# A change to a kernel

A Trainium2 kernel in raw Bass. Each change is traced through the code before it is run; then its result is given, and at the end why.

## The inputs

The reference program's inputs, by name, type and shape:

~~~text
x: float32 [128, 64, 1024]
itok_B_0_7: int32 [128]
itok_B_2182_4065: int32 [128]
itok_B_78_3631: int32 [128]
_lenS: int32 [128]
L0_cond_W_sess: float32 [8, 64, 128]
L0_cond_b_sess: float32 [8, 128]
L0_cond_W2: float32 [128, 64]
L0_cond_b2: float32 [64]
L1_cond_log_dt: float32 [64]
L1_cond_C: float32 [64, 64, 2]
L1_cond_log_A_real: float32 [64, 64]
L1_cond_A_imag: float32 [64, 64]
L1_cond_D: float32 [64]
~~~

## The kernel

This version passes the check below. Parts that the changes do not touch are left out, as marked.

~~~python
import math
from contextlib import ExitStack
import concourse.bass as bass
from concourse import mybir
ALU = mybir.AluOpType
ACT = mybir.ActivationFunctionType
AX_X = mybir.AxisListType.X
F32 = mybir.dt.float32
F16 = mybir.dt.float16
I32 = mybir.dt.int32
P = 128
SCALE = 256.0
UNSCALE = 1.0 / (SCALE * SCALE)
MAGIC = 12582912.0
TWO_PI_PARTS = (6.28125, 0.0019353071795864769)
LN2_PARTS = (0.693359375, -2.12194440054691e-04)
PI_BELOW = 3.1415925
LOWEST = -87.0
TWICE_SIN_HALF = (1.0176144365843791e-08, -3.095157979216937e-06, 0.0005208156304236139, -0.04166664486098041,
                  0.999999995696675)
COS_HALF = (-2.543995175047166e-10, 9.671914653951473e-08, -2.1700562699592253e-05, 0.0026041647592272,
            -0.12499999838779512, 0.9999999997790227)
# ... lines 23 to 39 left out
):
    B, H, T = x.shape
    S, _, HID = W_sess.shape
    N = A_imag.shape[1]
    assert B == P and HID == P and 2 * H == P and 2 * N == P
    HALF = T // 2
    PAIRS = B // 2
    NB = T // P
    CHUNK = 256
    CHUNKS = T // CHUNK
    PER = CHUNK // P
    TA = TB = 16
    BASES = (1, 4, 16, 64, 256)
    assert TA * TB == CHUNK and HALF == 512 and CHUNKS == 4 and PER == 2
    KROW = CHUNK + P
    S_SCALE = 16.0
    C_SCALE = SCALE * SCALE / S_SCALE
    x1_dram = nc.dram_tensor("x1_scratch", (H, B, T), F32).ap()
    k_dram = nc.dram_tensor("k_bounce", (H, CHUNK), F32).ap()
    k_scratch = nc.dram_tensor("k_halves", (2, H, KROW), F16)
    halves_dram = k_scratch.ap()
    NX = 8
    NW = 12
    XS = 12
    XO = XS - NX
    NS = 4
    NT = 4
    KG = 4
    HG = H // KG
    AHEAD = 3
    with ExitStack() as ctx:
        def sb(name, shape, dt):
            return ctx.enter_context(nc.sbuf_tensor(name, shape, dt))
        def sem(name):
            return ctx.enter_context(nc.semaphore(name))
        psum = ctx.enter_context(nc.psum_tensor("psum", [P, 8, HALF], F32))
# ... lines 76 to 98 left out
        zeros16 = sb("zeros16", [H, P], F16)
# ... lines 100 to 111 left out
        pow_c = sb("pow_c", [P, 4, 4, H], F32)
        pow_s = sb("pow_s", [P, 4, 4, H], F32)
# ... lines 114 to 118 left out
        outer = sb("outer", [P, H, TA], F32)
# ... lines 120 to 133 left out
        xt = sb("xt", [P, XS, T], F32)
# ... lines 135 to 162 left out
        s_bias = sem("s_bias")
# ... lines 164 to 173 left out
        s_parC = sem("s_parC")
# ... lines 175 to 190 left out
        o_ready = sem("o_ready")
        x1_ready = sem("x1_ready")
        t_loaded = [sem(f"t_loaded{n}") for n in range(NT)]
        c_loaded = [sem(f"c_loaded{n}") for n in range(NX)]
        out_stored = [sem(f"out_stored{n}") for n in range(NX)]
        c_last = sem("c_last")
        turned = sem("turned")
        u_hi_done = sem("u_hi_done")
# ... lines 199 to 207 left out
        in_split = sem("in_split")
        out_hi_done = sem("out_hi_done")
        out_split = sem("out_split")
        turn_made = sem("turn_made")
        state_made = sem("state_made")
        state_hi_done = sem("state_hi_done")
        state_split = sem("state_split")
        act_passed = sem("act_passed")
        pool_passed = sem("pool_passed")
        dve_passed = sem("dve_passed")
        tmp_done = sem("tmp_done")
        def hid_banks(s, j):
            at = 2 * (s % 2) if j == 0 else 4
            return psum[:, at:at + 2, :]
        mlp_banks = psum[:, 6:8, :]
        def flat(banks):
            return banks.rearrange("p a n -> p (a n)")
        def turn_bank(q):
            return psum[:, q, :]
        def y_bank(h, half):
            return psum[:, 2 + 2 * (h % 2) + half, :]
        def state_bank(c):
            at = 0 if c < 2 else B
            return psum[:, 6 if c == 0 else 7, at:at + B]
        in_bank = psum[:, 6, 0:CHUNK]
        mask = iota_t[:]
        small_col = {}
        def sm(name):
            if name not in small_col:
                small_col[name] = len(small_col)
            return small[:, small_col[name], :]
        kpsum = psum[:, 6, 0:HG * TB].rearrange("p (h b) -> p h b", b=TB)
        TRIG_PAIR = 8
        K_PAIR = 48
        SPLIT_PAIR = 56
        TOEP_PAIR = 59
        SHARE_PAIR = 40
        CSTEPS = H // NX
        EARLY = 2
        def parts_of(h):
            return 5 if h == 0 else 6 if h < EARLY else 2 if h < PARTED else 1
        PARTED = 5
        def by_dve(p):
            return p >= SHARE_PAIR and p % 2 == 1
        def act_halves(p):
            return p + 1 if p < SHARE_PAIR else SHARE_PAIR + (p - SHARE_PAIR) // 2 + 1
        def dve_halves(p):
            return (p - SHARE_PAIR) // 2 + 1
        def stored(p):
            return x1_stored[p % XS], 32 * (p // XS + 1)
        def load_rows(queue, h, begin, end):
            queue.dma_start(xt[begin:end, XO + h, :], x1_dram[h, begin:end, :]).then_inc(c_loaded[h], 16)
        block = ctx.enter_context(nc.Block())
        @block.sync
        def _(sp):
            for n, src in enumerate((channel_counts, session_ids, seq_lens)):
                sp.dma_start(ids_i[:, n, :], src.rearrange("(a b) -> a b", a=1)).then_inc(s_ids, 16)
            def load_x(p):
                sp.dma_start(xt[:, p % XS, :], x[2 * p:2 * p + 2].rearrange("b c t -> (b c) t")).then_inc(x_loaded[p % XS], 16)
            def store_x1(p):
                for j in range(2):
                    sp.dma_start(x1_dram[:, 2 * p + j:2 * p + j + 1, :].rearrange("c b t -> (c b) t"),
                                 xt[j * H:(j + 1) * H, p % XS, :]).then_inc(x1_stored[p % XS], 16)
            w_flat = w_tab[:].rearrange("p s h d -> p (s h d)")
            def offsets(at, n):
                _, values = nc.values_load_multi_w_load_instructions(
                    w_offset[0:1, 1, at:at + n], engines=[mybir.EngineType.SP],
                    min_val=0, max_val=(S - 1) * 2 * HID,
                    skip_runtime_bounds_check_because="w_offset is clamped to the table where it is made")
                return values
            def load_w(p, at):
                sp.dma_start(w_second[H:P, p % NW, :, :].rearrange("p h d -> p (h d)"),
                             w_flat[:, bass.ds(at, 2 * HID)]).then_inc(w_loaded[p % NW], 16)
            def stage1():
                for p in range(PAIRS):
                    if p % NX == 1 and p + NW - 1 < PAIRS:
                        at = offsets(p + NW - 1, min(NX, PAIRS - (p + NW - 1)))
                    if p == TRIG_PAIR:
                        store_zeros()
                    if p == K_PAIR + 2:
                        store_turned()
                    if p == K_PAIR + 4:
                        load_turned()
                    sp.wait_ge(x1_ready, 2 * p + 2)
                    if PAIRS - 4 <= p < PAIRS - 2:
                        for h in range(EARLY):
                            copy_rows(h, p)
                    store_x1(p)
                    q = p + XS - 2
                    if p >= 2 and q < PAIRS:
                        sp.wait_ge(*stored(q - XS))
                        load_x(q)
                    if p >= 1 and p + NW - 1 < PAIRS:
                        load_w(p + NW - 1, at[(p - 1) % NX])
                    if p == SPLIT_PAIR + 1:
                        store_kernel()
                    if TOEP_PAIR <= p < TOEP_PAIR + 2:
                        if p == TOEP_PAIR:
                            sp.wait_ge(s_kstored, 64)
                        load_toeplitz(p - TOEP_PAIR, p - TOEP_PAIR)
                    if p == PAIRS - 3:
                        for n in range(PAIRS - NX, PAIRS - 4):
                            sp.wait_ge(*stored(n))
                        for h in range(EARLY):
                            load_rows(sp, h, 2 * (PAIRS - NX), 2 * (PAIRS - 4))
                    if p == PAIRS - 1:
                        for h in range(EARLY + 1, PARTED):
                            load_rows(sp, h, 0, 2 * (PAIRS - NX))
            def store_turned():
                sp.wait_ge(s_kraw, 1)
                for g in range(KG):
                    sp.dma_start(k_dram[g * HG:(g + 1) * HG].rearrange("h (a b) -> a h b", b=TB),
                                 k_raw[g * 32:g * 32 + TA]).then_inc(s_kbounce, 16)
            def load_turned():
                sp.wait_ge(s_kbounce, 16 * KG)
                sp.dma_start(k_rows[:], k_dram).then_inc(s_krow, 16)
            def store_kernel():
                sp.wait_ge(s_ksplit, 1)
                for half, src in enumerate((k_hi, k_lo)):
                    sp.dma_start(halves_dram[half, :, 0:CHUNK], src[:]).then_inc(s_kstored, 16)
            def store_zeros():
                sp.wait_ge(s_zeros, 1)
                for half in range(2):
                    sp.dma_start(halves_dram[half, :, CHUNK:KROW], zeros16[:]).then_inc(s_kstored, 16)
            def load_toeplitz(h, slot):
                row = halves_dram[:, bass.ds(h, 1), :]
                sp.dma_start(toep[:, slot % NT, :, :], bass.AP(k_scratch, row.offset, [[1, P], [H * KROW, 2], [1, CHUNK]])
                             ).then_inc(t_loaded[slot % NT], 16)
            def copy_rows(h, p):
                sp.dma_start(xt[2 * p:2 * p + 2, XO + h, :], xt[h:H + h + 1:H, p % XS, :]).then_inc(c_loaded[h], 16)
            load_x(0)
            for ap, src in ((par[:, 0:N], log_A_real), (par[:, N:2 * N], A_imag),
                            (par[:, 2 * N:4 * N], C.rearrange("h n z -> h (n z)")), (ex[:, 0, :], log_dt.partition_broadcast(P))):
                sp.dma_start(ap, src).then_inc(s_par, 16)
            load_x(1)
            sp.wait_ge(s_offset, 1)
            at = offsets(0, NX)
            load_x(2)
            sp.dma_start(w2_sb[:], W2).then_inc(s_small, 16)
            sp.wait_ge(s_wsplit, 1)
            load_w(0, at[0])
            for j in range(2):
                sp.dma_start(b2_col[j * H:(j + 1) * H, :], b2.rearrange("(s a) -> s a", a=1)).then_inc(s_small, 16)
            load_w(1, at[1])
            sp.dma_start(d_col[:], D.rearrange("(s a) -> s a", a=1)).then_inc(s_small, 16)
            load_w(2, at[2])
            for p in range(3, NX):
                load_x(p)
                load_w(p, at[p])
            sp.dma_start(len_i[:], conv_lens.rearrange("(b a) -> b a", a=1)).then_inc(s_lens, 16)
            at = offsets(NX, NW - NX)
            for p in range(NX, NW):
                load_x(p)
                load_w(p, at[p - NX])
            stage1()
            def load_channel(h, slot):
                sp.dma_start(xt[:, XO + slot, :], x1_dram[bass.ds(h, 1)].rearrange("a b t -> (a b) t")).then_inc(c_loaded[slot], 16)
            def store_out(h, slot):
                sp.dma_start(out[:, bass.ds(h, 1), :].rearrange("b a t -> (b a) t"), xt[:, XO + slot, :]).then_inc(out_stored[slot], 16)
            def stage2_step(i, first, last):
                for s in range(NX):
                    h = i * NX + s
                    if last and s == NX - 1:
                        for half in range(2):
                            sp.wait_ge(out_ready, 2 * h + 1 + half)
                            cols = slice(half * HALF, (half + 1) * HALF)
                            sp.dma_start(out[:, h, cols], xt[:, XO + s, cols]).then_inc(out_stored[s], 16)
                    else:
                        sp.wait_ge(out_ready, 2 * h + 2)
                        store_out(h, s)
                    if not (last and s > 0) and not (first and s == 0):
                        nxt = (s + NX - 1) % NX
                        sp.wait_ge(out_stored[nxt], 16 * (i + (1 if s > 0 else 0)))
                        load_channel(h + NX - 1, nxt)
                    if not (last and s + NT >= NX):
                        load_toeplitz(h + NT, s)
            for p in range(PAIRS - 4, PAIRS):
                sp.wait_ge(*stored(p))
            for h in range(EARLY, PARTED):
                load_rows(sp, h, 2 * (PAIRS - NX), 2 * PAIRS)
            for h in range(PARTED, NX):
                load_channel(h, h)
                if h - PARTED < NT - 2:
                    load_toeplitz(h - PARTED + 2, h - PARTED + 2)
            stage2_step(0, True, False)
            with sp.Fori(1, CSTEPS - 1) as i:
                stage2_step(i, False, False)
            stage2_step(CSTEPS - 1, False, True)
            for s in range(NX):
                sp.wait_ge(out_stored[s], 16 * (CSTEPS + (1 if s == NX - 1 else 0)))
        @block.gpsimd
        def _(pool):
            nc.gpsimd.iota(iota_t[:], pattern=[[1, T]], base=0, channel_multiplier=0,
                           allow_small_or_imprecise_dtypes=True).then_inc(s_iota, 1)
            for n, base in enumerate(BASES):
                nc.gpsimd.memset(times[:, n:n + 1], float(base)).then_inc(s_iota, 1)
            nc.gpsimd.iota(part_index[:], pattern=[[0, 1]], base=0, channel_multiplier=1,
                           allow_small_or_imprecise_dtypes=True).then_inc(s_iota, 1)
            nc.gpsimd.memset(ident[:], 0.0).then_inc(s_ident0, 1)
            pool.wait_ge(s_ident0, 1)
            nc.gpsimd.affine_select(out=ident[:], in_=ident[:], compare_op=ALU.not_equal, fill=1.0, base=0,
                                    pattern=[[-1, P]], channel_multiplier=1).then_inc(s_ident, 1)
            done = [0]
            def link(ins):
                done[0] += 1
                ins.then_inc(s_pool, 1)
                pool.wait_ge(s_pool, done[0])
            mul = lambda o, a, b: nc.gpsimd.tensor_tensor(o, a, b, ALU.mult)
            add = lambda o, a, b: nc.gpsimd.tensor_tensor(o, a, b, ALU.add)
            sub = lambda o, a, b: nc.gpsimd.tensor_tensor(o, a, b, ALU.subtract)
            line = lambda o, a, m, c: nc.gpsimd.tensor_scalar(o, a, m, c, ALU.mult, ALU.add)
            shifted = lambda o, a, c, m: nc.gpsimd.tensor_scalar(o, a, c, m, ALU.add, ALU.mult)
            scaled = lambda o, a, m: nc.gpsimd.tensor_scalar(o, a, m, 1.0, ALU.mult, ALU.mult)
            pool.wait_ge(s_parC, 1)
            pool.wait_ge(s_par, 64)
            link(scaled(ex[:, 1, :], parT[:, 0, :], 1.0))
# ... lines 424 to 446 left out
            def over_times(v):
                return (v.unsqueeze(1).to_broadcast([P, 5, H]), times[:].unsqueeze(2).to_broadcast([P, 5, H]))
# ... lines 449 to 456 left out
            def polynomial(o, a, factors):
                link(line(o, a, factors[0], factors[1]))
                for c in factors[2:]:
                    link(mul(o, o, a))
                    link(shifted(o, o, c, 1.0))
# ... lines 462 to 470 left out
            for part in LN2_PARTS:
                link(scaled(turns, tab_k[:], -part))
                link(add(tab_re[:], tab_re[:], turns))
            polynomial(turns, tab_re[:], [1.0 / math.factorial(n) for n in range(7, -1, -1)])
            link(shifted(tab_re[:].bitcast(I32), tab_k[:], 127.0, float(1 << 23)))
            link(mul(tab_re[:], turns, tab_re[:]))
            scaled(ident2[:], ident[:, 0:N], 1.0)
            nc.gpsimd.memset(pow_c[:, :, 3, :], 1.0)
            link(nc.gpsimd.memset(pow_s[:, :, 3, :], 0.0))
            link(add(ident2[:], ident2[:], ident[:, N:P]))
            scaled(sm("sin"), tab_im[:, 0, :], 1.0)
            link(mul(tab_c[:], tab_c[:], tab_c[:]))
            link(scaled(sm("sin2"), tab_c[:, 0, :], 0.25))
            mul(tab_im[:], tab_im[:], tab_re[:])
            link(line(tab_c[:], tab_c[:], -0.5, 1.0))
            link(mul(tab_c[:], tab_c[:], tab_re[:]))
            one_c, one_s = tab_c[:, 0:4, :], tab_im[:, 0:4, :]
            scaled(pow_c[:, :, 2, :], one_c, 1.0)
            link(scaled(pow_s[:, :, 2, :], one_s, 1.0))
            for k in (1, 0):
                less_c, less_s = pow_c[:, :, k + 1, :], pow_s[:, :, k + 1, :]
                mul(pow_c[:, :, k, :], less_c, one_c)
                mul(pow_t[:], less_s, one_s)
                link(mul(pow_s[:, :, k, :], less_s, one_c))
                link(sub(pow_c[:, :, k, :], pow_c[:, :, k, :], pow_t[:]))
                link(mul(pow_t[:], less_c, one_s))
                link(add(pow_s[:, :, k, :], pow_s[:, :, k, :], pow_t[:]))
            def spread(dst_c, dst_s, base):
                shape = [P, H // 4, 4, 4]
                quarters = [slice(q * (H // 4), (q + 1) * (H // 4)) for q in range(4)]
                by_low = lambda t, hs: t[:, base, :, hs].rearrange("p k h -> p h k").unsqueeze(2).to_broadcast(shape)
                by_high = lambda t, hs: t[:, base + 1, :, hs].rearrange("p k h -> p h k").unsqueeze(3).to_broadcast(shape)
                split = lambda t, hs: t[:, hs].rearrange("p h (x y) -> p h x y", y=4)
                for a, b, dst, join in ((pow_c, pow_s, dst_c, sub), (pow_s, pow_c, dst_s, add)):
                    for hs in quarters:
                        mul(split(dst, hs), by_low(a, hs), by_high(pow_c, hs))
                        ins = mul(split(outer, hs), by_low(b, hs), by_high(pow_s, hs))
                    link(ins)
                    for hs in quarters:
                        ins = join(dst[:, hs], dst[:, hs], outer[:, hs])
                    link(ins)
            def in_quarters(op, *operands):
                for q in range(4):
                    ins = op(*(v[:, q * (H // 4):(q + 1) * (H // 4)] for v in operands))
                return ins
            def by_halves(dst, top, bottom, sign):
                link(in_quarters(lambda o, a: scaled(o, a, 1.0), dst[0:N], top[0:N]))
                link(in_quarters(lambda o, a: scaled(o, a, sign), dst[N:P], bottom[N:P]))
            spread(near_c[:, :, 1:], near_s[:, :, 1:], 0)
            scaled(near_c[:, :, 0], tab_c[:, 2, :], 1.0)
            link(scaled(near_s[:, :, 0], tab_im[:, 2, :], 1.0))
            by_halves(emat[:], near_c[:, :, 1:], near_s[:, :, 1:], 1.0)
            spread(far_c[:], far_s[:], 2)
# ... lines 524 to 529 left out
            sub(sm("er"), sm("er"), sm("sin2"))
            link(scaled(sm("ei"), sm("ei"), 0.5))
            scaled(sm("inv"), sm("inv"), 4.0)
            mul(sm("zr"), sm("er"), sm("a_re"))
            mul(sm("zr2"), sm("ei"), a_im)
# ... lines 535 to 585 left out
            def make_tables(i, s, first):
# ... lines 587 to 589 left out
                def near(t):
                    row = t[:, bass.ds(h, 1), 0:TB]
                    return bass.AP(row.tensor, row.offset, [row.ap[0], [1, 2], [0, TA], [1, TB]])
# ... lines 593 to 611 left out
                mul(turn_tab[:, at].rearrange("p f (k n) -> p (f k) n", n=N),
                    turn_hl[:, bass.ds(h, 1)].rearrange("p a f k -> p (a f k)").unsqueeze(2).to_broadcast([P, 4, N]),
                    ident2[:].unsqueeze(1).to_broadcast([P, 4, N])).then_inc(turn_made, 1)
                pool.wait_ge(gen_made, h + 1)
                pool.sem_inc(pool_passed, 1)
                scaled(out_tab[:, at, 0, :], gen[:, at, 0, :], C_SCALE).then_inc(out_hi_done, 1)
            for s in range(NX):
                make_tables(0, s, True)
# ... lines 620 to 623 left out
        def _(act):
            act.dma_start(ws_raw[:], W_sess.rearrange("s c d -> c s d")).then_inc(s_wraw, 16)
            act.dma_start(bs_sb[:], b_sess).then_inc(s_bs, 16)
            def split_hi(p):
                act.wait_ge(x_loaded[p % XS], 16 * (p // XS + 1))
                if p >= NS:
                    act.wait_ge(h_ready, p - NS + 1)
                act.sem_inc(act_passed, 1)
                nc.scalar.activation(xs[:, p % NS, 0, :], xt[:, p % XS, :], ACT.Copy,
                                     scale=channel_scale[:, p:p + 1]).then_inc(hi_by_act, 1)
            def evacuate_kernel():
                act.wait_ge(s_kmm, 1)
                nc.scalar.activation(k_raw[:], kpsum, ACT.Copy).then_inc(s_kraw, 1)
            def stage1(begin, end):
                for p in range(begin, end):
                    act.wait_ge(h_ready, p + 1)
                    if p >= 2:
                        act.wait_ge(o_ready, 2 * p - 2)
                    for j in (1, 0):
                        act.sem_inc(act_passed, 1)
                        nc.scalar.activation(hid[:, p % 2, j, :], flat(hid_banks(p, j)), ACT.Gelu,
                                             bias=bias_all[:, 2 * p + j:2 * p + j + 1],
                                             scale=UNSCALE).then_inc(gelu_done, 1)
                        if p == K_PAIR and j == 1:
                            evacuate_kernel()
                    if p + AHEAD < PAIRS and not by_dve(p + AHEAD):
                        split_hi(p + AHEAD)
                    if p == PAIRS - 4:
                        for n in range(PAIRS - XS, PAIRS - NX):
                            act.wait_ge(*stored(n))
                    if PAIRS - 4 <= p < PAIRS - 4 + EARLY + 1:
                        load_rows(act, p - (PAIRS - 4), 0, 2 * (PAIRS - NX))
            def copy_last_rows():
                for p in (PAIRS - 2, PAIRS - 1):
                    act.wait_ge(x1_ready, 2 * p + 2)
                    for h in range(EARLY):
                        done = c_last if h == 0 and p == PAIRS - 1 else c_loaded[h]
                        act.dma_start(xt[2 * p:2 * p + 2, XO + h, :], xt[h:H + h + 1:H, p % XS, :]).then_inc(done, 16)
            act.wait_ge(s_zeros, 1)
            nc.scalar.activation(warm[:], zeros16[:, 0:1], ACT.Gelu)
            act.wait_ge(s_wraw, 16)
            nc.scalar.activation(w_tab[:, :, 0, :], ws_raw[:], ACT.Copy, scale=SCALE).then_inc(s_whi, 1)
            act.wait_ge(s_scale, 1)
            for p in range(AHEAD):
                split_hi(p)
            act.wait_ge(s_bias, 1)
            stage1(0, TRIG_PAIR)
            act.wait_ge(s_re, 1)
            nc.scalar.activation(sm("t_step"), sm("re"), ACT.Tanh, scale=0.5).then_inc(s_trig, 1)
            stage1(TRIG_PAIR, PAIRS)
            copy_last_rows()
            def split_u(i, s, q):
                h = i * NX + s
                act.wait_ge(turned, 2 * h + q + 1)
                act.sem_inc(act_passed, 1)
                nc.scalar.activation(u_hi[:, s % 2, q * (NB // 2):(q + 1) * (NB // 2), :].rearrange("p k b -> p (k b)"),
                                     turn_bank(q), ACT.Copy, scale=SCALE).then_inc(u_hi_done, 1)
            def split_in(i, s):
                h = i * NX + s
                act.wait_ge(gen_turned, h + 1)
                nc.scalar.activation(in_tab[:, s % 2, 0].rearrange("p k m -> p (k m)"), in_bank, ACT.Copy,
                                     scale=SCALE).then_inc(in_hi_done, 1)
            def split_state(h, s, c):
                act.wait_ge(state_made, 3 * h + c + 1)
                nc.scalar.activation(state[:, s % 2, c, 0, :], state_bank(c), ACT.Copy,
                                     scale=S_SCALE * UNSCALE).then_inc(state_hi_done, 1)
            def unscale(h, s, half):
                act.wait_ge(conv_done, 2 * h + 2 - half)
                nc.scalar.activation(y_bank(s, half), y_bank(s, half), ACT.Copy, scale=UNSCALE).then_inc(y_scaled, 1)
            def step2(i, first, last):
# ... lines 694 to 718 left out
        def _(dve):
            chain = [0]
            def link(ins):
                chain[0] += 1
                ins.then_inc(s_chain, 1)
                dve.wait_ge(s_chain, chain[0])
            V = nc.vector
            V.memset(zeros16[:], 0.0).then_inc(s_zeros, 1)
            V.memset(ones_row[:], 1.0).then_inc(s_ones, 1)
            dve.wait_ge(s_iota, 7)
# ... lines 729 to 750 left out
            def spread_parameters():
                dve.wait_ge(s_par, 64)
                c_parts = par[:, 2 * N:4 * N].rearrange("h (n z) -> h n z", z=2)
                for k, v in enumerate((par[:, 0:N], par[:, N:2 * N], c_parts[:, :, 0], c_parts[:, :, 1])):
                    ins = V.tensor_copy(par2[:, k], v.unsqueeze(1).to_broadcast([H, 2, N]))
                ins.then_inc(s_par2, 1)
            def take_parameters():
                dve.wait_ge(s_parT, 1)
                V.tensor_copy(parT[:], psum[:, 6, 0:4 * H].rearrange("p (k h) -> p k h", k=4)).then_inc(s_parC, 1)
            def find_shortest():
                link(V.tensor_reduce(seq_min[:, 0:1], ids_f[:, 2, :], AX_X, ALU.min))
                link(V.tensor_copy(seq_min_i[:], seq_min[:, 0:1]))
            def reciprocals():
                dve.wait_ge(s_abs2, 1)
                dve.wait_ge(s_trig, 1)
                link(V.tensor_scalar(sm("one_minus_t"), sm("t_step"), -1.0, 1.0, ALU.mult, ALU.add))
                V.reciprocal(sm("inv"), sm("abs2"))
                V.reciprocal(sm("inv_t"), sm("one_minus_t")).then_inc(s_inv, 1)
            def split_hi(p):
                dve.wait_ge(h_ready, p - NS + 1)
                dve.wait_ge(x_loaded[p % XS], 16 * (p // XS + 1))
                dve.sem_inc(dve_passed, 1)
                V.tensor_scalar(xs[:, p % NS, 0, :], xt[:, p % XS, :], channel_scale[:, p:p + 1], None,
                                ALU.mult).then_inc(hi_by_dve, 1)
            def split_lo(p):
                if by_dve(p):
                    dve.wait_ge(hi_by_dve, dve_halves(p))
                else:
                    dve.wait_ge(hi_by_act, act_halves(p))
                V.scalar_tensor_tensor(out=xs[:, p % NS, 1, :], in0=xt[:, p % XS, :],
                                       scalar=channel_scale[:, p:p + 1], in1=xs[:, p % NS, 0, :],
                                       op0=ALU.mult, op1=ALU.subtract).then_inc(x_split, 1)
            def add_mlp(p, masked):
                s = p % XS
                if not masked:
                    for half in range(2):
                        cols = slice(half * HALF, (half + 1) * HALF)
                        dve.wait_ge(o_ready, 2 * p + half + 1)
                        V.scalar_tensor_tensor(out=xt[:, s, cols], in0=mlp_banks[:, half, :], scalar=b2_col[:, 0:1],
                                               in1=xt[:, s, cols], op0=ALU.add, op1=ALU.add).then_inc(x1_ready, 1)
                    return
                dve.wait_ge(o_ready, 2 * p + 2)
                if p > 0:
                    dve.wait_ge(x1_ready, 2 * p)
                dve.sem_inc(dve_passed, 1)
                V.tensor_scalar(tmp[:], flat(mlp_banks), b2_col[:, 0:1], None, ALU.add).then_inc(tmp_done, 1)
                dve.wait_ge(tmp_done, 2 * p + 1)
                V.scalar_tensor_tensor(out=tmp[:], in0=iota_t[:], scalar=seq_pair[:, p:p + 1],
                                       in1=tmp[:], op0=ALU.is_lt, op1=ALU.mult).then_inc(tmp_done, 1)
                dve.wait_ge(tmp_done, 2 * p + 2)
                V.tensor_tensor(xt[:, s, :], xt[:, s, :], tmp[:], ALU.add).then_inc(x1_ready, 2)
            def stage1(masked):
                for p in range(PAIRS):
                    if p == TRIG_PAIR:
                        reciprocals()
                    if p + AHEAD < PAIRS:
                        if by_dve(p + AHEAD):
                            split_hi(p + AHEAD)
                        split_lo(p + AHEAD)
                    add_mlp(p, masked)
            def split_u(i, s, q):
                h = i * NX + s
                blocks = slice(q * (NB // 2), (q + 1) * (NB // 2))
                dve.wait_ge(u_hi_done, 2 * h + q + 1)
                V.scalar_tensor_tensor(out=u_lo[:, s % 2, blocks, :].rearrange("p k b -> p (k b)"),
                                       in0=turn_bank(q), scalar=SCALE,
                                       in1=u_hi[:, s % 2, blocks, :].rearrange("p k b -> p (k b)"),
                                       op0=ALU.mult, op1=ALU.subtract).then_inc(u_split, 1)
            def split_in(i, s):
                h = i * NX + s
                dve.wait_ge(in_hi_done, h + 1)
                V.scalar_tensor_tensor(out=in_tab[:, s % 2, 1].rearrange("p k m -> p (k m)"), in0=in_bank, scalar=SCALE,
                                       in1=in_tab[:, s % 2, 0].rearrange("p k m -> p (k m)"),
                                       op0=ALU.mult, op1=ALU.subtract).then_inc(in_split, 1)
            def split_out(i, s):
                h = i * NX + s
                dve.wait_ge(out_hi_done, h + 1)
                dve.sem_inc(dve_passed, 1)
                V.scalar_tensor_tensor(out=out_tab[:, s % 2, 1, :], in0=gen[:, s % 2, 0, :], scalar=C_SCALE,
                                       in1=out_tab[:, s % 2, 0, :], op0=ALU.mult, op1=ALU.subtract).then_inc(out_split, 1)
            def split_state(h, s, c):
                dve.wait_ge(state_hi_done, 3 * h + c + 1)
                V.scalar_tensor_tensor(out=state[:, s % 2, c, 1, :], in0=state_bank(c), scalar=S_SCALE * UNSCALE,
                                       in1=state[:, s % 2, c, 0, :], op0=ALU.mult, op1=ALU.subtract).then_inc(state_split, 1)
            def finish(h, s, half):
                dve.wait_ge(y_scaled, 2 * h + 2 - half)
                dve.sem_inc(dve_passed, 1)
                y = y_bank(s, half)
                backwards = bass.AP(y.tensor, y.offset + HALF - 1, [y.ap[0], [-1, HALF]])
                cols = slice((1 - half) * HALF, (2 - half) * HALF)
                V.copy_predicated(xt[:, XO + s % NX, cols], mask[:, cols].bitcast(I32), backwards).then_inc(out_ready, 1)
            def step2(i, first, last):
                for s in range(NX):
# ... lines 844 to 849 left out
                    if first and s == 1:
                        dve.wait_ge(c_last, 16)
                    if begun:
                        finish(h - 1, s - 1, 1)
# ... lines 854 to 861 left out
            def stage2():
                dve.wait_ge(s_lens, 16)
                link(V.tensor_copy(len_f[:], len_i[:]))
                dve.wait_ge(x1_ready, 2 * PAIRS)
                split_u(0, 0, 0)
                split_in(0, 0)
# ... lines 868 to 871 left out
                with dve.Fori(1, CSTEPS - 1) as i:
                    step2(i, False, False)
                step2(CSTEPS - 1, False, True)
                for half in (1, 0):
                    finish(H - 1, NX - 1, half)
            spread_parameters()
            split_lo(0)
            dve.wait_ge(s_biasmm, 1)
            V.tensor_copy(bias_all[:], psum[:, 7, 0:B]).then_inc(s_bias, 1)
            take_parameters()
            find_shortest()
# ... lines 883 to 887 left out
            shortest = dve.value_load(seq_min_i[0:1, 0:1])
            before = chain[0]
            with dve.If(shortest >= T):
                stage1(False)
                stage2()
            chain[0] = before
            with dve.Else():
                stage1(True)
                stage2()
        @block.tensor
        def _(pe):
            M = nc.tensor.matmul
            def keep_busy(n):
                for _ in range(n):
                    M(psum[:, 0, 0:P], zeros16[:], zeros16[:], start=True, stop=True)
            pe.wait_ge(s_zeros, 1)
            keep_busy(8)
            pe.wait_ge(s_ones, 1)
            pe.wait_ge(s_idsf, 1)
            M(psum[:, 3, 0:3 * B], ones_row[:], ids_f[:].rearrange("a n b -> a (n b)"), start=True, stop=True).then_inc(s_idsmm, 1)
            keep_busy(16)
            pe.wait_ge(s_bs, 16)
            pe.wait_ge(s_onehot, 1)
            M(psum[:, 7, 0:B], bs_sb[:], onehot[:], start=True, stop=True).then_inc(s_biasmm, 1)
            def turn_parameters():
                pe.wait_ge(s_par2, 1)
                pe.wait_ge(s_ident, 1)
                for k in range(4):
                    ins = nc.tensor.transpose(psum[:, 6, k * H:(k + 1) * H], par2[:, k].rearrange("h a n -> h (a n)"),
                                              ident[0:H, 0:H])
                ins.then_inc(s_parT, 1)
            w_flat = w_tab[:].rearrange("p s h d -> p (s h d)")
            def offsets(i):
                _, values = nc.values_load_multi_w_load_instructions(
                    w_offset[0:1, 0, bass.ds(i * NX, NX)], engines=[mybir.EngineType.PE],
                    min_val=0, max_val=(S - 1) * 2 * HID,
                    skip_runtime_bounds_check_because="w_offset is clamped to the table where it is made")
                return values
            def hidden(p, at):
                pe.wait_ge(w_loaded[p % NW], 16 * (p // NW + 1))
                pe.wait_ge(x_split, p + 1)
                if p > 0:
                    pe.wait_ge(gelu_done, 2 * p - 1)
                for bank in range(2):
                    cols = slice(bank * HALF, (bank + 1) * HALF)
                    for n, (weight, half) in enumerate(((0, 0), (0, 1), (1, 0))):
                        M(hid_banks(p, 0)[:, bank, :], w_flat[:, bass.ds(at + weight * HID, HID)],
                          xs[0:H, p % NS, half, cols], start=n == 0, stop=n == 2)
                        ins = M(hid_banks(p, 1)[:, bank, :], w_second[H:P, p % NW, weight, :],
                                xs[H:P, p % NS, half, cols], start=n == 0, stop=n == 2)
                ins.then_inc(h_ready, 1)
            def output(p):
                pe.wait_ge(gelu_done, 2 * p + 2)
                for bank in range(2):
                    if p > 0:
                        pe.wait_ge(x1_ready, 2 * p - 1 + bank)
                    for j in range(2):
                        ins = M(mlp_banks[j * H:(j + 1) * H, bank, :], w2_sb[:],
                                hid[:, p % 2, j, bank * HALF:(bank + 1) * HALF], start=True, stop=True)
                    ins.then_inc(o_ready, 1)
            def kernel_products():
                pe.wait_ge(s_gmat, 1)
                pe.wait_ge(x1_ready, 2 * K_PAIR - 2)
                for n in range(HG):
                    for g in range(KG):
                        h = g * HG + n
                        ins = M(kpsum[g * 32:g * 32 + TA, n, :], far_u[:, h, 0, :], emat[:, h, :], start=True, stop=True)
                ins.then_inc(s_kmm, 1)
            def stage1():
                for p in range(PAIRS):
                    if p % NX == 0:
                        at = offsets(p // NX)
                    hidden(p, at[p % NX])
                    if p == 1:
                        pe.wait_ge(s_small, 64)
                        pe.wait_ge(s_parC, 1)
                    if p == K_PAIR:
                        kernel_products()
                        pe.wait_ge(s_kraw, 1)
                    if p > 0:
                        output(p - 1)
                output(PAIRS - 1)
            turn_parameters()
            keep_busy(16)
            pe.wait_ge(s_offset, 1)
            pe.wait_ge(s_wsplit, 1)
            stage1()
            def turn(i, s, q, first):
                h = i * NX + s
                if q == 0:
                    pe.wait_ge(c_loaded[s], 16 * (i + parts_of(s)))
                if not (first and s == 0):
                    pe.wait_ge(u_split, 2 * h - 1 + q)
                for b in range(NB // 2):
                    k = q * (NB // 2) + b
                    ins = nc.tensor.transpose(turn_bank(q)[:, b * P:(b + 1) * P], xt[:, XO + s, k * P:(k + 1) * P], ident[:])
                ins.then_inc(turned, 1)
            def turn_first(q):
                rows = 2 * (PAIRS - 1)
                if q == 0:
                    pe.wait_ge(c_loaded[0], 16 * parts_of(0))
                for b in range(NB // 2):
                    k = q * (NB // 2) + b
                    block = slice(k * P, (k + 1) * P)
                    nc.tensor.transpose(turn_bank(q)[:, b * P:b * P + rows], xt[0:rows, XO, block], ident[0:rows, 0:rows])
                    ins = M(turn_bank(q)[:, b * P + rows:(b + 1) * P], xt[:, (PAIRS - 1) % XS, block], ident[:, 0:H + 1:H],
                            start=True, stop=True)
                ins.then_inc(turned, 1)
            def turn_gen(i, s):
                h = i * NX + s
                pe.wait_ge(gen_made, h + 1)
                for b in range(PER):
                    ins = nc.tensor.transpose(in_bank[:, b * P:(b + 1) * P], gen[:, s % 2, 1, b * P:(b + 1) * P], ident[:])
                ins.then_inc(gen_turned, 1)
            TERMS = ((0, 0), (0, 1), (1, 0))
# ... lines 1003 to 1023 left out
            def chunk_of_y(s, c):
                at = CHUNK * (1 - c % 2)
                return y_bank(s, 1 - c // 2)[:, at:at + CHUNK]
            def own(i, s, first):
                h = i * NX + s
                pe.wait_ge(t_loaded[s % NT], 16 * (i * (NX // NT) + s // NT + 1))
                if not (first and s < 2):
                    pe.wait_ge(out_ready, 2 * h - 2)
                for c in range(CHUNKS):
                    y = chunk_of_y(s, c)
                    for b in range(PER):
                        for n, (half, u) in enumerate(TERMS):
                            M(y[:, 0:CHUNK - b * P], u_halves[u][:, s % 2, PER * c + b, :], toep[:, s % NT, half, b * P:CHUNK],
                              start=c % 2 == 0 and b == 0 and n == 0, stop=False)
            def carried(h, s, c):
                if c == 1:
                    pe.wait_ge(out_split, h + 1)
                pe.wait_ge(state_split, 3 * h + c)
                for n, (half, u) in enumerate(TERMS):
                    ins = M(chunk_of_y(s, c), state[:, s % 2, c - 1, u, :], out_tab[:, s % 2, half, :],
                            start=False, stop=c % 2 == 1 and n == 2)
                if c % 2 == 1:
                    ins.then_inc(conv_done, 1)
            def step2(i, first, last):
                for s in range(NX):
# ... lines 1049 to 1061 left out
                    own(i, s, first)
            pe.wait_ge(x1_ready, 2 * PAIRS - 1)
            turn_first(0)
            turn_gen(0, 0)
            pe.wait_ge(x1_ready, 2 * PAIRS)
            turn_first(1)
            step2(0, True, False)
# ... lines 1069 to 1073 left out
_INS = ['x', 'itok_B_0_7', 'itok_B_2182_4065', 'itok_B_78_3631', '_lenS', 'L0_cond_W_sess', 'L0_cond_b_sess',
        'L0_cond_W2', 'L0_cond_b2', 'L1_cond_log_dt', 'L1_cond_C', 'L1_cond_log_A_real', 'L1_cond_A_imag', 'L1_cond_D']
_OUTS = [((128, 64, 1024), 'float32')]
def kernel(**inputs):
# ... lines 1078 to 1083 left out
    for name in _INS:
        a = _np.ascontiguousarray(inputs[name])
        arrays[f"in_{name}_dram"] = a
        args.append(nc.dram_tensor(f"in_{name}_dram", a.shape, _mybir.dt.from_np(a.dtype), kind="ExternalInput").ap())
    for i, (shape, dtype) in enumerate(_OUTS):
        dt = _mybir.dt.from_np(_np.dtype(dtype))
        args.append(nc.dram_tensor(f"out_{i}_dram", shape, dt, kind="ExternalOutput").ap())
# ... lines 1091 to 1095 left out
~~~

## The check

Each version is built for the chip and then run in the instruction-level simulator with its race detector on. The run must end, and the outputs must be finite and agree with the reference within bounds. A version can fail by a data race, a semaphore race, a deadlock, NaN or inf, wrong values, a read of memory that it has not written, or a refusal by the build. The simulator fills memory that was never written with NaN and refuses most reads of bytes that still belong to an earlier tile. The race detector takes semaphore waits and drains, with what follows from them, as order. Queue order serves between TensorE's matmuls and transposes, except in the row-tile case below; on another engine it does not order a compute instruction's write after an earlier compute instruction's read, whatever the distance. It also counts as data races, when nothing orders them, two engines on one PSUM bank and 32-partition quadrant, reads included; two matmuls from different row tiles of one tiling mode into one bank and quadrant; and two Pool instructions in which different Q7 cores both read or both write the same 16 partitions, the cores being counted from each operand's start partition. A wait on an engine's compute instruction covers its earlier compute instructions. Most reads of SBUF or PSUM bytes last written under another tensor's name are refused, padding included.

## Change 1, to the kernel above

~~~diff
--- before.py
+++ after.py
@@ -217,9 +217,9 @@
         dve_passed = sem("dve_passed")
         tmp_done = sem("tmp_done")
         def hid_banks(s, j):
-            at = 2 * (s % 2) if j == 0 else 4
+            at = 2 * (s % 2) if j == 0 else 4 if s == 0 else 6
             return psum[:, at:at + 2, :]
-        mlp_banks = psum[:, 6:8, :]
+        mlp_banks = psum[:, 4:6, :]
         def flat(banks):
             return banks.rearrange("p a n -> p (a n)")
         def turn_bank(q):
@@ -236,17 +236,17 @@
             if name not in small_col:
                 small_col[name] = len(small_col)
             return small[:, small_col[name], :]
-        kpsum = psum[:, 6, 0:HG * TB].rearrange("p (h b) -> p h b", b=TB)
+        kpsum = psum[:, 4, 0:HG * TB].rearrange("p (h b) -> p h b", b=TB)
         TRIG_PAIR = 8
-        K_PAIR = 48
-        SPLIT_PAIR = 56
-        TOEP_PAIR = 59
+        K_PAIR = 49
+        SPLIT_PAIR = 54
+        TOEP_PAIR = 58
         SHARE_PAIR = 40
         CSTEPS = H // NX
         EARLY = 2
         def parts_of(h):
-            return 5 if h == 0 else 6 if h < EARLY else 2 if h < PARTED else 1
-        PARTED = 5
+            return NX if h == 0 else NX + 1 if h < EARLY else 2 if h < PARTED else 1
+        PARTED = 4
         def by_dve(p):
             return p >= SHARE_PAIR and p % 2 == 1
         def act_halves(p):
@@ -255,6 +255,9 @@
             return (p - SHARE_PAIR) // 2 + 1
         def stored(p):
             return x1_stored[p % XS], 32 * (p // XS + 1)
+        def copy_rows(queue, h, p):
+            done = c_last if h == 0 and p == PAIRS - 1 else c_loaded[h]
+            queue.dma_start(xt[2 * p:2 * p + 2, XO + h, :], xt[h:H + h + 1:H, p % XS, :]).then_inc(done, 16)
         def load_rows(queue, h, begin, end):
             queue.dma_start(xt[begin:end, XO + h, :], x1_dram[h, begin:end, :]).then_inc(c_loaded[h], 16)
         block = ctx.enter_context(nc.Block())
@@ -284,15 +287,20 @@
                         at = offsets(p + NW - 1, min(NX, PAIRS - (p + NW - 1)))
                     if p == TRIG_PAIR:
                         store_zeros()
+                    if p == K_PAIR:
+                        store_turned()
                     if p == K_PAIR + 2:
-                        store_turned()
-                    if p == K_PAIR + 4:
                         load_turned()
                     sp.wait_ge(x1_ready, 2 * p + 2)
-                    if PAIRS - 4 <= p < PAIRS - 2:
+                    if PAIRS - NX + 2 <= p < PAIRS - 4:
                         for h in range(EARLY):
-                            copy_rows(h, p)
+                            copy_rows(sp, h, p)
                     store_x1(p)
+                    if p == PAIRS - NX + 1:
+                        for h in range(EARLY):
+                            sp.wait_ge(*stored(PAIRS - XS + h))
+                            for n in (p - 1, p):
+                                copy_rows(sp, h, n)
                     q = p + XS - 2
                     if p >= 2 and q < PAIRS:
                         sp.wait_ge(*stored(q - XS))
@@ -305,11 +313,6 @@
                         if p == TOEP_PAIR:
                             sp.wait_ge(s_kstored, 64)
                         load_toeplitz(p - TOEP_PAIR, p - TOEP_PAIR)
-                    if p == PAIRS - 3:
-                        for n in range(PAIRS - NX, PAIRS - 4):
-                            sp.wait_ge(*stored(n))
-                        for h in range(EARLY):
-                            load_rows(sp, h, 2 * (PAIRS - NX), 2 * (PAIRS - 4))
                     if p == PAIRS - 1:
                         for h in range(EARLY + 1, PARTED):
                             load_rows(sp, h, 0, 2 * (PAIRS - NX))
@@ -333,8 +336,6 @@
                 row = halves_dram[:, bass.ds(h, 1), :]
                 sp.dma_start(toep[:, slot % NT, :, :], bass.AP(k_scratch, row.offset, [[1, P], [H * KROW, 2], [1, CHUNK]])
                              ).then_inc(t_loaded[slot % NT], 16)
-            def copy_rows(h, p):
-                sp.dma_start(xt[2 * p:2 * p + 2, XO + h, :], xt[h:H + h + 1:H, p % XS, :]).then_inc(c_loaded[h], 16)
             load_x(0)
             for ap, src in ((par[:, 0:N], log_A_real), (par[:, N:2 * N], A_imag),
                             (par[:, 2 * N:4 * N], C.rearrange("h n z -> h (n z)")), (ex[:, 0, :], log_dt.partition_broadcast(P))):
@@ -385,6 +386,8 @@
                 sp.wait_ge(*stored(p))
             for h in range(EARLY, PARTED):
                 load_rows(sp, h, 2 * (PAIRS - NX), 2 * PAIRS)
+            for n in range(EARLY):
+                sp.wait_ge(c_loaded[n], 16 * parts_of(n))
             for h in range(PARTED, NX):
                 load_channel(h, h)
                 if h - PARTED < NT - 2:
@@ -496,18 +499,22 @@
                 link(mul(pow_t[:], less_c, one_s))
                 link(add(pow_s[:, :, k, :], pow_s[:, :, k, :], pow_t[:]))
             def spread(dst_c, dst_s, base):
-                shape = [P, H // 4, 4, 4]
-                quarters = [slice(q * (H // 4), (q + 1) * (H // 4)) for q in range(4)]
-                by_low = lambda t, hs: t[:, base, :, hs].rearrange("p k h -> p h k").unsqueeze(2).to_broadcast(shape)
-                by_high = lambda t, hs: t[:, base + 1, :, hs].rearrange("p k h -> p h k").unsqueeze(3).to_broadcast(shape)
-                split = lambda t, hs: t[:, hs].rearrange("p h (x y) -> p h x y", y=4)
+                shape = [P, H // 2, 3, 3]
+                halves = [slice(q * (H // 2), (q + 1) * (H // 2)) for q in range(2)]
+                by_low = lambda t, hs: t[:, base, 0:3, hs].rearrange("p k h -> p h k").unsqueeze(2).to_broadcast(shape)
+                by_high = lambda t, hs: t[:, base + 1, 0:3, hs].rearrange("p k h -> p h k").unsqueeze(3).to_broadcast(shape)
+                square = lambda t, hs: t[:, hs].rearrange("p h (x y) -> p h x y", y=4)
+                inner = lambda t, hs: square(t, hs)[:, :, 0:3, 0:3]
+                every = slice(0, H)
                 for a, b, dst, join in ((pow_c, pow_s, dst_c, sub), (pow_s, pow_c, dst_s, add)):
-                    for hs in quarters:
-                        mul(split(dst, hs), by_low(a, hs), by_high(pow_c, hs))
-                        ins = mul(split(outer, hs), by_low(b, hs), by_high(pow_s, hs))
+                    for hs in halves:
+                        mul(inner(dst, hs), by_low(a, hs), by_high(pow_c, hs))
+                        ins = mul(inner(outer, hs), by_low(b, hs), by_high(pow_s, hs))
                     link(ins)
-                    for hs in quarters:
-                        ins = join(dst[:, hs], dst[:, hs], outer[:, hs])
+                    scaled(square(dst, every)[:, :, 3, :], a[:, base].rearrange("p k h -> p h k"), 1.0)
+                    scaled(square(dst, every)[:, :, 0:3, 3], a[:, base + 1, 0:3].rearrange("p k h -> p h k"), 1.0)
+                    for hs in halves:
+                        ins = join(inner(dst, hs), inner(dst, hs), inner(outer, hs))
                     link(ins)
             def in_quarters(op, *operands):
                 for q in range(4):
@@ -651,14 +658,21 @@
                     if p == PAIRS - 4:
                         for n in range(PAIRS - XS, PAIRS - NX):
                             act.wait_ge(*stored(n))
-                    if PAIRS - 4 <= p < PAIRS - 4 + EARLY + 1:
+                    if PAIRS - 4 <= p < PAIRS - 4 + EARLY:
                         load_rows(act, p - (PAIRS - 4), 0, 2 * (PAIRS - NX))
+                    if p == PAIRS - 2:
+                        act.wait_ge(x1_ready, 2 * (PAIRS - 4) + 2)
+                        for h in range(EARLY):
+                            copy_rows(act, h, PAIRS - 4)
             def copy_last_rows():
-                for p in (PAIRS - 2, PAIRS - 1):
-                    act.wait_ge(x1_ready, 2 * p + 2)
-                    for h in range(EARLY):
-                        done = c_last if h == 0 and p == PAIRS - 1 else c_loaded[h]
-                        act.dma_start(xt[2 * p:2 * p + 2, XO + h, :], xt[h:H + h + 1:H, p % XS, :]).then_inc(done, 16)
+                for h in range(EARLY):
+                    for p in (PAIRS - 3, PAIRS - 2):
+                        act.wait_ge(x1_ready, 2 * p + 2)
+                        copy_rows(act, h, p)
+                load_rows(act, EARLY, 0, 2 * (PAIRS - NX))
+                act.wait_ge(x1_ready, 2 * PAIRS)
+                for h in range(EARLY):
+                    copy_rows(act, h, PAIRS - 1)
             act.wait_ge(s_zeros, 1)
             nc.scalar.activation(warm[:], zeros16[:, 0:1], ACT.Gelu)
             act.wait_ge(s_wraw, 16)
@@ -897,9 +911,9 @@
         @block.tensor
         def _(pe):
             M = nc.tensor.matmul
-            def keep_busy(n):
+            def keep_busy(n, bank=0):
                 for _ in range(n):
-                    M(psum[:, 0, 0:P], zeros16[:], zeros16[:], start=True, stop=True)
+                    M(psum[:, bank, 0:P], zeros16[:], zeros16[:], start=True, stop=True)
             pe.wait_ge(s_zeros, 1)
             keep_busy(8)
             pe.wait_ge(s_ones, 1)
@@ -926,7 +940,7 @@
             def hidden(p, at):
                 pe.wait_ge(w_loaded[p % NW], 16 * (p // NW + 1))
                 pe.wait_ge(x_split, p + 1)
-                if p > 0:
+                if p > 1:
                     pe.wait_ge(gelu_done, 2 * p - 1)
                 for bank in range(2):
                     cols = slice(bank * HALF, (bank + 1) * HALF)
@@ -957,10 +971,12 @@
                 for p in range(PAIRS):
                     if p % NX == 0:
                         at = offsets(p // NX)
+                    if p == 1:
+                        pe.wait_ge(s_parC, 1)
+                        pe.wait_ge(s_bias, 1)
                     hidden(p, at[p % NX])
                     if p == 1:
                         pe.wait_ge(s_small, 64)
-                        pe.wait_ge(s_parC, 1)
                     if p == K_PAIR:
                         kernel_products()
                         pe.wait_ge(s_kraw, 1)
~~~

### Trace

1. The diff in order.
 - `hid_banks`: j=1 uses banks 4-5 for p=0 and 6-7 afterwards. `mlp_banks` moves to 4-5, `kpsum` to bank 4.
 - K_PAIR 49, SPLIT_PAIR 54, TOEP_PAIR 58; `parts_of` gives 8, 9, 2, 1; PARTED 4.
 - `copy_rows` becomes shared, with `c_last` for h=0, p=63.
 - SP stage1: `store_turned`/`load_turned` move earlier; row copies at p=57, 58, 59; the p=61 block (stored waits and two `load_rows`) goes.
 - SP after stage1: new waits on `c_loaded[0]` and `c_loaded[1]` before `load_channel`.
 - Pool `spread`: 3x3 inner products plus copied edges.
 - ACT: pair 60 copied at p=62; `copy_last_rows` reordered; channel 2 rows loaded there.
 - PE: `keep_busy` gets a bank argument; `hidden(1)` drops its gelu wait; `s_parC` and `s_bias` are waited before it.

2. Banks at the start. `hidden(0)` writes 0-1 and 4-5, `hidden(1)` writes 2-3 and 6-7. Banks 6 and 7 held the transposed parameters and the bias; their DVE readers increment `s_parC` and `s_bias`, both now waited before `hidden(1)`. Can those waits hang? DVE reaches both copies after `split_lo(0)`, which needs no `hidden(1)`. `output(0)` writes 4-5 after `gelu_done` >= 2, so both reads of pair 0 are done. `hidden(2)` waits 3, which covers the j=1 read of pair 1 on 6-7. Closed.

3. Kernel products. At p=49 PE has issued outputs through 47, and `pe.wait_ge(x1_ready, 2 * K_PAIR - 2)` is 96, so pairs 0..47 have been added and bank 4 is free. ACT reads it after `s_kmm`, and PE waits `s_kraw` before `output(48)`. ACT reaches the evacuation with `h_ready` 50 and `o_ready` 96, both available. SP waits `s_kraw` at p=49, having served pair 48; pair 49's weights came at p=38 and its x at p=39. No cycle is visible. Partitions outside the written 16 of each 32 hold earlier finite MLP results.

4. Entry to stage 2. PE's `output(63)` waited `gelu_done` 128, so banks 0-3 and 6-7 are read out. The wait for `x1_ready` 128 precedes `turn_first(1)` and `step2`, so 4-5 are free for `y_bank` of channel 1. `turn_gen(0, 0)` on bank 6 follows all Gelu reads. Closed.

5. `spread`. Index 3 of the powers is (1, 0). Row x=3 must equal low[y]: `scaled(square(dst, every)[:, :, 3, :], a[:, base]...)` has shape [P, 64, 4] on both sides. Column y=3 for x=0..2 must equal high[x]: `a[:, base + 1, 0:3]`, shape [P, 64, 3]. For the sine, a is `pow_s`, and low_s·1 + low_c·0 agrees. The inner, row and column writes are disjoint and cover 9+4+3=16. Joins read products after `link(ins)`, and the final link covers the edge copies. All operands begin at partition 0 with at most three free dimensions, as `by_low` already had. Closed.

6. Counts for early channels. `c_loaded[0]` receives one `load_rows` and copies of pairs 56..62, which is 8; pair 63 goes to `c_last`. `c_loaded[1]` receives 1+8=9. Both match `parts_of`. Channels 2 and 3 get rows 0:112 and rows 112:128, which is 2 each. Channels 4..7 get 1. The channel 8 load into slot 0 is issued by SP after its own new waits, so it cannot stand in for a part.

7. Destinations of the copies. Slots 4 and 5 last held pairs 52 and 53. At p=57 SP waits `stored(52)` for h=0 and `stored(53)` for h=1 before writing. Their sources, slots 8..11 and 0..3, are read after `x1_ready`; ACT waits 122 for pair 60, then 124, 126 and 128. `output(60)` already precedes Gelu 62 through `o_ready` 122, so ACT's wait does not hang. Slot 7 at p=63 needs `stored(55)`: ACT waited it at p=60 before the Gelus of pair 61, and `x1_ready` 128 follows from those. Closed.

8. The removed p=61 block carried waits besides its loads:
 `for n in range(PAIRS - NX, PAIRS - 4): sp.wait_ge(*stored(n))`, meaning pairs 56..59, `x1_stored[8..11]` >= 160.
 Does another wait take their place? The load_x waits are `stored(q - XS)` = `stored(p - 2)`, with q < 64, so p <= 53, ending at `stored(51)`. The new SP waits at p=57 are 52 and 53. ACT's loop `range(PAIRS - XS, PAIRS - NX)` is 52..55. After stage1 SP waits `range(PAIRS - 4, PAIRS)`, pairs 60..63, on `x1_stored[0..3]` >= 192. None touches semaphores 8..11 at 160. The largest value asked of them is 128, by `stored(44..47)`.

9. Who needs those stores? Directly afterwards:
 `for h in range(EARLY, PARTED): load_rows(sp, h, 2 * (PAIRS - NX), 2 * PAIRS)`.
 For h=2 this reads `x1_dram[2, 112:128, :]`. Rows 112..119 are pairs 56..59, written by the DMAs of `store_x1(56)` to `store_x1(59)`. For h=3 it is the same rows of channel 3. No completion of those writes is waited on.

10. Could the same SP queue order them? The Trainium skill's DMA page, under "Two DMAs through the same engine are not ordered", says a DMA that reads what an earlier DMA writes can see stale data even on one queue, and that the full completion semaphore is the ordering available. Waiting on pair 63's semaphore therefore says nothing about pair 56's. `x1_ready` orders the adds before the stores, not the stores' completion.

11. Do the new waits on `c_loaded[0]` (128) and `c_loaded[1]` (144) help? They come after the two `load_rows`, and they count the SBUF row copies, which are DMAs apart from the stores. They do protect the copies' reads of slots 8..11. The stores also read those slots, for instance `xt[j * H:(j + 1) * H, 8, :]` for pair 56, and `load_channel(4, 4)` overwrites slot 8 while also reading all of `x1_dram[4]`. Neither side is ordered after `store_x1(56)`. Channels 5..7 repeat this on slots 9..11.

12. Could an unseen line supply the order? The SP program is printed whole through these loads. The omitted parts of `make_tables`, `step2` and `stage2` are on other engines; no printed SP wait before the loads ties to a `stored(56..59)` wait there. Masked and unmasked `add_mlp` both lie before the stores and leave this unchanged.

13. Weighing: bank moves, table arithmetic, part counts and deadlock candidates closed. The lost waits leave a DRAM read after write and an SBUF overwrite after read without order on every schedule. The first to be met should be `load_rows(sp, 2, 112, 128)` against the stores of pairs 56..59. The race detector is expected to report a data race there.

Verdict before the run: it fails with a data race (chance of passing: 9 in 100).

### Result

The version passed the check. It also gave the right result on a Trainium2 chip.

## Why change 1 passed

A near version failed with a data race:

~~~text
RaceCondition: Single-core race (core 0)
READ(xt) without proper synchronization with prior op WRITE(xt) which is DVE instruction #223, but this READ is only synchronized with DVE instructions through #220. The current op is SDMA packets on HWDGE queue of Activation (qActDynamicHW) engines 0,1 (#4 on engine 0).
[cut]
~~~

From that version to this one:

~~~diff
--- before.py
+++ after.py
@@ -662,4 +662,5 @@
                         load_rows(act, p - (PAIRS - 4), 0, 2 * (PAIRS - NX))
                     if p == PAIRS - 2:
+                        act.wait_ge(x1_ready, 2 * (PAIRS - 4) + 2)
                         for h in range(EARLY):
                             copy_rows(act, h, PAIRS - 4)
~~~

The removed `sp.wait_ge(*stored(n))` lines for pairs 56..59 lose nothing. Before the row loads SP still runs `for p in range(PAIRS - 4, PAIRS): sp.wait_ge(*stored(p))`, so `x1_stored[0..3]` reach 192. SP issues the stores of pairs 56..59 earlier on the same queue. Each is a 64-row copy, hence k = 16, like the stores of pairs 60..63. The Trainium skill's DMA page says each engine's semaphore increment is a strongly ordered write that lands only after every earlier write from that engine. The full count from all 16 engines therefore covers the older stores, and likewise their reads of slots 8..11 before `load_channel` overwrites those.

The easiest place to break is ACT's new copy of pair 60 at p = 62. Its Gelu wait, `o_ready` 122, proves only that the matmuls of pair 60 ended, not that DVE has added them into `xt`. `act.wait_ge(x1_ready, 2 * (PAIRS - 4) + 2)` waits for that add. Without it, an Activation-queue DMA read `xt` ordered only through DVE #220 while the write was #223, likely the add of pair 60. The wait cannot block for ever: from ACT, `output(60)` and DVE's add of pair 60 need only instructions already issued.

The trace in hindsight. Step 10 went wrong: "Waiting on pair 63's semaphore therefore says nothing about pair 56's." It used the warning that a later data descriptor may finish first, and did not check the same page's rule for the semaphore increment, which is strongly ordered. That page's counterexample is a later k = 1 DMA after a k = 16 one. Here `store_x1` moves `xt[j * H:(j + 1) * H, p % XS, :]`, 64 rows for every pair, so the later stores use the same 16 engines; the printed shapes show this.

Step 9's "No completion of those writes is waited on", step 11's "Neither side is ordered after `store_x1(56)`" and step 13's verdict fall with it. Step 7 was right: it has the sources read after `x1_ready`, names ACT's 122 wait for pair 60 and shows that it does not hang; it did not say that this wait is what the copy's safety rests on.

To carry over. When a change drops a wait on an HWDGE store, check whether a later full-count wait on the same queue covers all the engines the older store used. When it moves an SBUF copy to another queue, find the wait for the last compute write of its source; a wait for that write's input is not enough.
